# A change to a kernel

A Trainium2 kernel in Tile for eight cores. Each change is traced through the code before it is run; then its result is given, and at the end why.

## The inputs

From the reference program:

~~~python
kernel_name = 'mk_macaron_d1_jaxref_r8_b7d470'
_drawn_inputs = setup_float32
def setup_float32(seed: int=0):
    np.random.seed(seed)
    _w = jnp.asarray
    def _L0_attn_setup():
        import jax, jax.numpy as jnp
        import numpy as np
        B, T, C = (4, 512, 128)
        H = 16
        D = C // H
        W_SCALE = 0.02
        key = jax.random.key(0)
        ks = jax.random.split(key, 9)
        inp = {'x': jax.random.normal(ks[0], (B, T, C), dtype=jnp.float32)}
        for i, nm in enumerate(['q', 'k', 'v', 'o']):
            inp[f'W{nm}'] = jax.random.normal(ks[1 + i], (C, C), dtype=jnp.float32) * W_SCALE
            inp[f'b{nm}'] = jnp.zeros((C,), dtype=jnp.float32)
        return inp
    _L0_attn_in = _L0_attn_setup()
    def _L0_ffn_setup():
        import jax, jax.numpy as jnp
        import numpy as np
        E = 8
        K = 2
        CAP_FACTOR = 1.0
        key = jax.random.key(0)
        k0, k1, k2, k3 = jax.random.split(key, 4)
        B, S, M, H = (4, 256, 128, 512)
        x = jax.random.normal(k0, (B, S, M), jnp.float32)
        wg = jax.random.normal(k1, (M, E), jnp.float32) * 0.02
        w1 = jax.random.normal(k2, (E, M, H), jnp.float32) * 0.02
        b1 = jnp.zeros((E, H), jnp.float32)
        w2 = jax.random.normal(k3, (E, H, M), jnp.float32) * 0.02
        b2 = jnp.zeros((E, M), jnp.float32)
        return {'x': x, 'wg': wg, 'w1': w1, 'b1': b1, 'w2': w2, 'b2': b2}
    _L0_ffn_in = _L0_ffn_setup()
    _d = {'L0_attn_x': _L0_attn_in['x'], 'L0_attn_Wq': _L0_attn_in['Wq'], 'L0_attn_bq': _L0_attn_in['bq'], 'L0_attn_Wk': _L0_attn_in['Wk'], 'L0_attn_bk': _L0_attn_in['bk'], 'L0_attn_Wv': _L0_attn_in['Wv'], 'L0_attn_bv': _L0_attn_in['bv'], 'L0_attn_Wo': _L0_attn_in['Wo'], 'L0_attn_bo': _L0_attn_in['bo'], 'L0_ffn_wg': _L0_ffn_in['wg'], 'L0_ffn_w1': _L0_ffn_in['w1'], 'L0_ffn_b1': _L0_ffn_in['b1'], 'L0_ffn_w2': _L0_ffn_in['w2'], 'L0_ffn_b2': _L0_ffn_in['b2']}
    _x0 = _d['L0_attn_x']
    _d['L0_attn_x'] = jax.random.normal(jax.random.fold_in(jax.random.key(0), 1), (8, 512, 128), dtype=_x0.dtype)
    del _x0
    return _d
def setup_float32(seed=0):
    import zlib
    import numpy as np
    out = dict(_drawn_inputs(seed))
    spreads = {'L0_attn_bq': (0.0, 2.0),
     'L0_attn_bk': (0.0, 2.0),
     'L0_attn_bv': (0.0, 0.369),
     'L0_attn_bo': (0.0, 0.1),
     'L0_ffn_b1': (0.0, 0.381),
     'L0_ffn_b2': (0.0, 0.1)}
    factors = {'L0_attn_Wq': 37.826, 'L0_attn_Wk': 23.844, 'L0_attn_Wv': 8.0}
    for name, (base, spread) in spreads.items():
        noise = np.random.default_rng([zlib.crc32(name.encode()), seed]).standard_normal(out[name].shape)
        drawn = base * np.exp(spread * noise) if base else spread * noise
        out[name] = jnp.asarray(drawn.astype(out[name].dtype))
    for name, factor in factors.items():
        out[name] = (out[name] * factor).astype(out[name].dtype)
    return out
def setup_inputs():
    return {k: jnp.asarray(v).astype(jnp.bfloat16) for k, v in setup_float32(0).items()}
~~~

## The kernel

This version passes the check below.

~~~python
import ml_dtypes
import numpy as np
import concourse.bass as bass
from concourse import mybir
from concourse.kernels.custom_comms.mesh import tile_mesh_allgather_device
BF = mybir.dt.bfloat16
F32 = mybir.dt.float32
ALU = mybir.AluOpType
ACTF = mybir.ActivationFunctionType
AX = mybir.AxisListType
GROUPS = [list(range(8))]
CAP = 1024.0
def input_shard_spec():
    return {"L0_attn_x": (("core_a", "core_b", "hbm"), None, None)}
def bc(ap, axis, n):
    a = ap.unsqueeze(axis)
    shape = list(a.shape)
    shape[axis] = n
    return a.to_broadcast(shape)
def kernel(tc, ins, outs):
    nc = tc.nc
    x, out = ins["L0_attn_x"], outs[0]
    p = np.arange(128)
    ident = np.eye(128)
    lstr = (p[:, None] < p[None, :]).astype(np.float64)
    blk16 = ((p[:, None] // 8) == np.arange(16)[None, :]).astype(np.float64)
    bmask = ((p[:, None] // 8) == (p[None, :] // 8)).astype(np.float64)
    fold = np.eye(128)
    fold[127, :] = -1.0
    fold[:, 127] = 0.0
    ctab = nc.inline_tensor(
        np.concatenate([ident, fold, lstr, bmask, blk16], 1).astype(ml_dtypes.bfloat16), name="ctab"
    )
    lt = np.zeros((8, 8, 128), np.float32)
    for me in range(8):
        lt[me, :me, :] = 1.0
    ltab = nc.inline_tensor(lt.astype(ml_dtypes.bfloat16), name="ltab")
    with (
        tc.sbuf_pool(name="const", bufs=1) as cp,
        tc.sbuf_pool(name="work", bufs=1) as wp,
        tc.sbuf_pool(name="hp", bufs=6) as hp,
        tc.sbuf_pool(name="prp", bufs=4) as prp,
        tc.psum_pool(name="pu", bufs=4) as pu,
        tc.psum_pool(name="py", bufs=2) as py,
        tc.psum_pool(name="pm", bufs=2) as pm,
    ):
        x_bf = cp.tile([128, 4, 128], BF, name="x_bf")
        xr = x[:, :, :].rearrange("b (p j) c -> p (b j) c", p=128)
        ct = cp.tile([128, 528], BF, name="ct")
        wg = cp.tile([128, 8], BF, name="wg")
        w1r = cp.tile([128, 8, 512], BF, name="w1r")
        w1 = cp.tile([128, 8, 512], BF, name="w1")
        w2 = cp.tile([128, 8, 4, 128], BF, name="w2")
        wraw = cp.tile([128, 4, 128], BF, name="wraw")
        w1v = ins["L0_ffn_w1"][:, :, :].rearrange("e c h -> c e h")
        w2v = ins["L0_ffn_w2"][:, :, :].rearrange("e (p k) c -> p e k c", k=4)
        nc.sync.dma_start(out=x_bf[:, 0:2, :], in_=xr[:, 0:2, :])
        nc.scalar.dma_start(out=x_bf[:, 2:4, :], in_=xr[:, 2:4, :])
        nc.sync.dma_start(out=ct[:], in_=ctab[:, :])
        nc.scalar.dma_start(out=wg[:], in_=ins["L0_ffn_wg"][:, :])
        nc.scalar.preload_act_table_set("natural_log_exp_and_others")
        for e in (slice(0, 1), slice(1, 2), slice(2, 4), slice(4, 6), slice(6, 8)):
            nc.sync.dma_start(out=w1r[:, e, :], in_=w1v[:, e, :])
        idn, fld, lst, bm, b16 = ct[:, 0:128], ct[:, 128:256], ct[:, 256:384], ct[:, 384:512], ct[:, 512:528]
        pid = nc.gpsimd.partition_id()
        lme = cp.tile([8, 128], BF, name="lme")
        nc.gpsimd.dma_start(out=lme[:], in_=ltab[bass.ds(pid, 1), :, :].rearrange("o r p -> (o r) p"))
        b2s = cp.tile([8, 128], BF, name="b2s")
        nc.sync.dma_start(out=w1[127:128, :, :], in_=ins["L0_ffn_b1"][:, :].unsqueeze(0))
        nc.sync.dma_start(out=b2s[:], in_=ins["L0_ffn_b2"][:, :])
        nc.sync.dma_start(out=w2[:, 0:2, :, :], in_=w2v[:, 0:2, :, :])
        bkv = cp.tile([2, 256], BF, name="bkv")
        nc.gpsimd.memset(bkv[:, 0:128], 1.0)
        nc.gpsimd.memset(bkv[:, 128:256], 0.0)
        bq2 = cp.tile([2, 128], BF, name="bq2")
        nc.gpsimd.memset(bq2[:], 1.0)
        bo = cp.tile([1, 128], BF, name="bo")
        hold = cp.tile([1, 32], BF, name="hold")
        def late_loads(cnt):
            nc.sync.dma_start(out=hold[:], in_=cnt)
            nc.sync.dma_start(out=w2[:, 2:4, :, :], in_=w2v[:, 2:4, :, :])
            nc.sync.dma_start(out=w2[:, 4:8, :, :], in_=w2v[:, 4:8, :, :])
            for i, n in enumerate("qkvo"):
                nc.sync.dma_start(out=wraw[:, i, :], in_=ins["L0_attn_W" + n][:, :])
            nc.sync.dma_start(out=bkv[0:1, 0:128], in_=ins["L0_attn_bk"][:].unsqueeze(0))
            nc.sync.dma_start(out=bkv[0:1, 128:256], in_=ins["L0_attn_bv"][:].unsqueeze(0))
            nc.sync.dma_start(out=bq2[0:1, :], in_=ins["L0_attn_bq"][:].unsqueeze(0))
            nc.sync.dma_start(out=bo[:], in_=ins["L0_attn_bo"][:].unsqueeze(0))
        junk = cp.tile([128, 512], BF, name="junk")
        nc.vector.memset(junk[:], 1.0)
        one2 = cp.tile([2, 512], BF, name="one2")
        nc.vector.memset(one2[:], 1.0)
        onec = cp.tile([128, 1], BF, name="onec")
        nc.vector.memset(onec[:], 1.0)
        one8 = cp.tile([8, 128], BF, name="one8")
        nc.vector.memset(one8[:], 1.0)
        epsr = cp.tile([1, 8], BF, name="epsr")
        for e in range(8):
            nc.vector.memset(epsr[:, e : e + 1], -1e-7 * e)
        e127 = cp.tile([1, 128], BF, name="e127")
        nc.vector.memset(e127[:], 0.0)
        nc.vector.memset(e127[:, 127:128], 1.0)
        epst = cp.tile([128, 1], F32, name="epst")
        nc.vector.memset(epst[:], 1e-5)
        neg1 = cp.tile([128, 1], F32, name="neg1")
        nc.vector.memset(neg1[:], -1.0)
        H0, H1 = slice(0, 2), slice(2, 4)
        G3, Q2, Q3 = slice(0, 3), slice(2, 3), slice(3, 4)
        UNITS = [(js, e) for js in (H0, Q2, Q3) for e in range(8)]
        xnf = []
        for i in range(2):
            t = wp.tile([128, 4, 128], BF, name="xnf%d" % i)
            nc.gpsimd.memset(t[:, :, 127:128], 1.0)
            xnf.append(t)
        class Norm:
            def __init__(self, xin, xn, tg, ncol):
                self.xin, self.xn, self.tg, self.ncol = xin, xn, tg, ncol
                self.st = wp.tile([128, 4, 6], F32, name="st" + tg)
                self.mv = wp.tile([128, 4, 2], F32, name="mv" + tg)
                self.lg = wp.tile([128, 4], F32, name="lg" + tg)
                self.rs = wp.tile([128, 4], F32, name="rs" + tg)
                self.xt = wp.tile([128, 4, 128], BF, name="xt" + tg)
            def moments(self, js, src=None):
                for j in range(js.start, js.stop):
                    nc.vector.bn_stats(self.st[:, j, :], self.xin[:, j, :] if src is None else src[:, j - js.start, :])
            def scales(self, js):
                for j in range(js.start, js.stop):
                    nc.vector.bn_aggr(self.mv[:, j, :], self.st[:, j, :])
                nc.scalar.activation(self.lg[:, js], self.mv[:, js, 1], ACTF.Ln, bias=epst[:])
                nc.scalar.activation(self.rs[:, js], self.lg[:, js], ACTF.Exp, scale=-0.5)
            def stats(self, js, src=None):
                self.moments(js, src)
                self.scales(js)
            def normalise(self, js, src=None):
                for j in range(js.start, js.stop):
                    x_j = self.xin[:, j, 0 : self.ncol] if src is None else src[:, j - js.start, 0 : self.ncol]
                    nc.vector.tensor_scalar(
                        self.xn[:, j, 0 : self.ncol], x_j,
                        self.mv[:, j, 0:1], self.rs[:, j : j + 1], ALU.subtract, ALU.mult,
                    )
            def transpose(self, js, on_act=False):
                n = js.stop - js.start
                tp = pm.tile([128, n, 128], BF, name="tp", tag="m")
                for j in range(js.start, js.stop):
                    nc.tensor.transpose(tp[:, j - js.start, :], self.xn[:, j, :], idn)
                if on_act:
                    nc.scalar.activation(self.xt[:, js, :], tp[:], ACTF.Copy)
                else:
                    nc.vector.tensor_copy(self.xt[:, js, :], tp[:])
            def apply(self, js, on_act=False):
                self.normalise(js)
                self.transpose(js, on_act)
        class Ffn:
            def __init__(self, xin, nrm, tg, res, dve_relu):
                self.xin, self.xt, self.tg, self.res = xin, nrm.xt, tg, res
                self.w1k = w1[:].rearrange("c e (p k) -> c e k p", k=4)
                self.hs = {}
                self.first = []
                self.dve_relu = dve_relu
                self.ys = {}
                self.mx = wp.tile([128, 4, 8], F32, name="mx" + tg)
                self.acc = wp.tile([128, 4, 128], F32, name="acc" + tg)
                self.lps = None
            def logits(self, js):
                if self.lps is None:
                    self.lps = pm.tile([128, 4, 8], F32, name="lps" + self.tg, tag="m")
                for j in range(js.start, js.stop):
                    nc.tensor.matmul(self.lps[:, j, :], lhsT=self.xt[:, j, :], rhs=wgf[:, 0:8], start=True, stop=False)
                    nc.tensor.matmul(self.lps[:, j, :], lhsT=self.xt[:, j, :], rhs=wgf[:, 8:16], start=False, stop=True)
                for j in range(js.start, js.stop):
                    nc.vector.max(self.mx[:, j, :], self.lps[:, j, :])
            def counts(self):
                tg, mx = self.tg, self.mx
                M = wp.tile([128, 4, 2, 8], BF, name="M" + tg)
                self.M = M
                nc.vector.tensor_tensor(M[:], bc(self.lps[:], 2, 2), bc(mx[:, :, 0:2], 3, 8), ALU.is_equal)
                Mf = M[:].rearrange("p j k e -> p j (k e)")
                self.Mf = Mf
                cps = pm.tile([1, 2, 16], F32, name="cps", tag="m")
                for i in range(2):
                    nc.tensor.matmul(cps[:], lhsT=onec[:], rhs=Mf[:, 2 * i : 2 * i + 2, :], start=(i == 0), stop=(i == 1))
                cnt = wp.tile([1, 32], BF, name="cnt" + tg)
                nc.vector.tensor_copy(cnt[:], cps[:].rearrange("p i f -> p (i f)"))
                every = wp.tile([8, 32], BF, name="every" + tg)
                self.every, self.cnt = every, cnt
                with tc.collective(replica_groups=GROUPS, shared_outs=[every[:]], sems=1) as cc:
                    (recv,) = cc.sems
                    inc = cc.remote_dma_broadcast_einops(
                        every[:], cnt[:], remote_sem=recv, repeat="R p f -> S (R p) f"
                    )
                    cc.wait_inc(recv, inc, acquire=[every[:]])
            def ratio(self):
                tg, mx = self.tg, self.mx
                self.d = wp.tile([128, 4], F32, name="d" + tg)
                self.ex = wp.tile([128, 4], F32, name="ex" + tg)
                nc.vector.tensor_tensor(self.d[:], mx[:, :, 1], mx[:, :, 0], ALU.subtract)
                nc.scalar.activation(self.ex[:], self.d[:], ACTF.Exp)
            def weights(self):
                tg, d, ex = self.tg, self.d, self.ex
                g = wp.tile([128, 4, 2], F32, name="g" + tg)
                nc.vector.tensor_scalar(d[:], ex[:], 1.0, 2.0, ALU.add, ALU.mult)
                nc.vector.reciprocal(g[:, :, 0], d[:])
                nc.vector.tensor_tensor(g[:, :, 1], g[:, :, 0], ex[:], ALU.mult)
                self.MG = wp.tile([128, 4, 2, 8], F32, name="MG" + tg)
                nc.vector.tensor_tensor(self.MG[:], self.M[:], bc(g[:], 3, 8), ALU.mult)
            def positions(self):
                Mf = self.Mf
                self.pos = pm.tile([128, 4, 16], F32, name="pos", tag="m")
                for j in range(4):
                    nc.tensor.matmul(self.pos[:], lhsT=lst, rhs=bc(Mf[:, j, :], 1, 4), start=(j == 0), stop=False)
                for j in range(3):
                    nc.tensor.matmul(self.pos[:, j + 1 : 4, :], lhsT=idn, rhs=bc(Mf[:, j, :], 1, 3 - j), start=False, stop=False)
            def gates(self):
                tg, every, pos = self.tg, self.every, self.pos
                for i in range(2):
                    nc.tensor.matmul(pos[:], lhsT=lme[:], rhs=bc(every[:, 16 * i : 16 * i + 16], 1, 4), start=False, stop=False)
                    nc.tensor.matmul(
                        pos[:, :, 8:16], lhsT=one8[:], rhs=bc(every[:, 16 * i : 16 * i + 8], 1, 4), start=False, stop=(i == 1)
                    )
                V = wp.tile([128, 4, 16], F32, name="V" + tg)
                nc.vector.scalar_tensor_tensor(
                    V[:], pos[:], CAP, self.MG[:].rearrange("p j k e -> p j (k e)"), ALU.is_lt, ALU.mult
                )
                self.G = wp.tile([128, 4, 8], F32, name="G" + tg)
                nc.vector.tensor_tensor(self.G[:], V[:, :, 0:8], V[:, :, 8:16], ALU.add)
                self.Gb = wp.tile([128, 4, 8], BF, name="Gb" + tg)
                nc.vector.tensor_tensor(self.Gb[:], V[:, :, 0:8], V[:, :, 8:16], ALU.add)
            def bias2a(self):
                gtp = pm.tile([8, 4, 128], F32, name="gtp", tag="m")
                for j in range(4):
                    nc.tensor.matmul(gtp[:, j, :], lhsT=self.Gb[:, j, :], rhs=idn, start=True, stop=True)
                self.gt = wp.tile([8, 4, 128], BF, name="gt" + self.tg)
                nc.scalar.activation(self.gt[:], gtp[:], ACTF.Copy)
            def bias2b(self):
                bps = pm.tile([128, 4, 128], F32, name="bps", tag="m")
                for j in range(4):
                    nc.tensor.matmul(bps[:, j, :], lhsT=self.gt[:, j, :], rhs=b2s[:], start=True, stop=True)
                nc.vector.tensor_tensor(self.acc[:], bps[:], self.xin[:], ALU.add)
            def up(self, u):
                js, e = UNITS[u]
                n = js.stop - js.start
                h = hp.tile([128, 4, 128 * n], BF, name="h", tag="h")
                self.hs[u] = h
                rhs = self.xt[:, js, :].rearrange("c j t -> c (j t)")
                kk = 4 // n
                for a in range(n):
                    ps = pu.tile([128, kk, 128 * n], F32, name="ups", tag="u")
                    for k in range(kk):
                        nc.tensor.matmul(ps[:, k, :], lhsT=self.w1k[:, e, kk * a + k, :], rhs=rhs, start=True, stop=True)
                    if a == n - 1 and u in self.dve_relu:
                        nc.vector.tensor_scalar(h[:, kk * a : kk * a + kk, :], ps[:], 0.0, None, ALU.max)
                    else:
                        nc.scalar.activation(h[:, kk * a : kk * a + kk, :], ps[:], ACTF.Relu)
            def down(self, u):
                js, e = UNITS[u]
                n = js.stop - js.start
                y = py.tile([128, n, 128], F32, name="y", tag="y")
                self.ys[u] = y
                for j in range(n):
                    for k in range(4):
                        nc.tensor.matmul(
                            y[:, j, :], lhsT=self.hs[u][:, k, 128 * j : 128 * j + 128], rhs=w2[:, e, k, :],
                            start=(k == 0), stop=(k == 3),
                        )
            def combine(self, u):
                js, e = UNITS[u]
                n = js.stop - js.start
                y = self.ys[u]
                if n == 1 or e >= 6:
                    for i in range(n):
                        j = js.start + i
                        nc.vector.scalar_tensor_tensor(
                            (self.res if e == 7 else self.acc)[:, j, :], y[:, i, :], self.G[:, j, e : e + 1],
                            self.acc[:, j, :], ALU.mult, ALU.add,
                        )
                else:
                    pr = prp.tile([128, n, 128], F32, name="pr", tag="pr")
                    nc.vector.tensor_tensor(pr[:], y[:], bc(self.G[:, js, e], 2, 128), ALU.mult)
                    if u <= 1:
                        self.first.append(pr)
                    else:
                        self.gather(js, pr)
            def gather(self, js, pr):
                nc.gpsimd.tensor_tensor(self.acc[:, js, :], self.acc[:, js, :], pr[:], ALU.add)
            def run(self, n0, hook):
                self.weights()
                self.positions()
                done = 0
                def lower(upto):
                    nonlocal done
                    while done < 24 and done <= upto:
                        self.down(done)
                        if done == 2:
                            self.bias2b()
                            for pr in self.first:
                                self.gather(H0, pr)
                        self.combine(done)
                        hook("down", done)
                        if done == 0:
                            self.bias2a()
                        done += 1
                for u in range(n0, 24):
                    self.up(u)
                    hook("up", u)
                    if u == n0:
                        self.gates()
                    else:
                        lower(min(u - 2 if u < 10 else u - 3, done + 1))
                hook("last", 23)
                lower(23)
        ENG = {mybir.EngineType.SP, mybir.EngineType.PE, mybir.EngineType.Activation, mybir.EngineType.DVE}
        with tc.manual_schedule(engines=ENG):
            def keep_warm(n):
                warm = py.tile([128, 512], F32, name="warm", tag="y")
                for i in range(n):
                    nc.tensor.matmul(warm[:], lhsT=junk[:, 0:128], rhs=junk[:], start=True, stop=True)
            def tick_over(n):
                warm = py.tile([128, 512], F32, name="warm", tag="y")
                for i in range(n):
                    nc.tensor.matmul(warm[:, 0:128], lhsT=junk[:, 0:128], rhs=junk[:, 0:128], start=True, stop=True)
            keep_warm(6)
            n1 = Norm(x_bf, xnf[0], "1", 127)
            n1.stats(H0)
            n1.stats(H1)
            wgp = pm.tile([128, 8], F32, name="wgp", tag="m")
            nc.tensor.matmul(wgp[:], lhsT=e127[:], rhs=epsr[:], start=True, stop=False)
            nc.tensor.matmul(wgp[:], lhsT=fld, rhs=wg[:], start=False, stop=True)
            tick_over(4)
            wgf = cp.tile([128, 16], BF, name="wgf")
            x1 = wp.tile([128, 4, 128], F32, name="x1")
            f1 = Ffn(x_bf, n1, "1", x1, ())
            def fold_w1(e, on_act):
                wps = pm.tile([128, 512], F32, name="wps", tag="m")
                nc.tensor.matmul(wps[:], lhsT=fld, rhs=w1r[:, e, :], start=True, stop=True)
                if on_act:
                    nc.scalar.activation(w1[0:127, e, :], wps[0:127, :], ACTF.Copy)
                else:
                    nc.vector.tensor_copy(w1[0:127, e, :], wps[0:127, :])
            n1.normalise(H0)
            n1.normalise(H1)
            nc.vector.tensor_copy(wgf[:, 0:8], wgp[:])
            nc.vector.tensor_tensor(wgf[:, 8:16], wgp[:], wgf[:, 0:8], ALU.subtract)
            n1.transpose(H0, True)
            tick_over(3)
            fold_w1(0, True)
            n1.transpose(H1)
            tick_over(4)
            f1.logits(H0)
            fold_w1(1, True)
            f1.logits(H1)
            f1.ratio()
            f1.up(0)
            f1.counts()
            late_loads(f1.cnt[:])
            fold_w1(2, False)
            tick_over(4)
            def fold_rest(u):
                if u <= 5:
                    fold_w1(u + 2, False)
            xn2 = wp.tile([128, 4, 128], BF, name="xn2")
            n2 = Norm(x1, xn2, "2", 128)
            xt2 = n2.xt
            fq = wp.tile([128, 512], BF, name="fq")
            eq = wp.tile([128, 512], F32, name="eq")
            rq = wp.tile([128, 512], F32, name="rq")
            fk = wp.tile([128, 4, 128], BF, name="fk")
            ek = wp.tile([128, 4, 128], F32, name="ek")
            rk = wp.tile([128, 4, 128], F32, name="rk")
            vv = wp.tile([128, 4, 144], BF, name="vv")
            nc.gpsimd.memset(vv[:, :, 128:144], 1.0)
            wt = cp.tile([128, 4, 128], BF, name="wt")
            def prep_attn():
                wps = pm.tile([128, 4, 128], BF, name="wtp", tag="m")
                for i in range(4):
                    nc.tensor.transpose(wps[:, i, :], wraw[:, i, :], idn)
                nc.scalar.activation(wt[:], wps[:], ACTF.Copy)
            kq = {}
            def project(js, pools):
                n = js.stop - js.start
                kp, vp, qp = (p.tile([128, n, 128], F32, name="kvq", tag=t) for p, t in pools)
                for i in range(n):
                    nc.tensor.matmul(kp[:, i, :], lhsT=one2[:, 0:128], rhs=bkv[:, 0:128], start=(i == 0), stop=False)
                    nc.tensor.matmul(vp[:, i, :], lhsT=one2[:, 0:128], rhs=bkv[:, 128:256], start=(i == 0), stop=False)
                nc.tensor.matmul(qp[:], lhsT=bq2[:], rhs=one2[:, 0 : 128 * n], start=True, stop=False)
                kq[js.start] = kp, vp, qp[:].rearrange("c j t -> c (j t)")
            def project2(js):
                kp, vp, qp = kq[js.start]
                for w, y in ((1, kp), (2, vp)):
                    for j in range(js.start, js.stop):
                        nc.tensor.matmul(
                            y[:, j - js.start, :], lhsT=xt2[:, j, :], rhs=wt[:, w, :], start=False, stop=(j == js.stop - 1)
                        )
                nc.tensor.matmul(qp, lhsT=wt[:, 0, :], rhs=xt2[:, js, :].rearrange("c j t -> c (j t)"), start=False, stop=True)
            def phi_k1(js):
                kp, vp, qp = kq[js.start]
                nc.vector.tensor_scalar(rk[:, js, :], kp[:], 1.0, None, ALU.min)
                nc.scalar.activation(ek[:, js, :], rk[:, js, :], ACTF.Exp, bias=neg1[:])
            def phi_k2(js):
                nc.vector.tensor_tensor(fk[:, js, :], ek[:, js, :], kq[js.start][0][:], ALU.max)
            def copy_v(js):
                nc.scalar.activation(vv[:, js, 0:128], kq[js.start][1][:], ACTF.Copy)
            def phi_q1(js):
                qp = kq[js.start][2]
                ts = slice(128 * js.start, 128 * js.stop)
                nc.scalar.activation(rq[:, ts], qp, ACTF.Relu, bias=1.0, scale=-1.0)
            def phi_qe(js):
                ts = slice(128 * js.start, 128 * js.stop)
                nc.scalar.activation(eq[:, ts], rq[:, ts], ACTF.Exp, scale=-1.0)
            def phi_q2(js):
                ts = slice(128 * js.start, 128 * js.stop)
                nc.vector.tensor_tensor(fq[:, ts], eq[:, ts], kq[js.start][2], ALU.max)
            spun = {}
            def spin(n):
                if "t" not in spun:
                    spun["t"] = pm.tile([128, 512], F32, name="spun", tag="m")
                for i in range(n):
                    nc.tensor.matmul(spun["t"][:, 0:128], lhsT=junk[:, 0:128], rhs=junk[:, 0:128], start=True, stop=True)
            x1h = wp.tile([128, 4, 128], BF, name="x1h")
            x1l = wp.tile([128, 4, 128], BF, name="x1l")
            def split(js):
                nc.gpsimd.tensor_copy(x1h[:, js, :], x1[:, js, :])
                nc.gpsimd.tensor_tensor(x1l[:, js, :], x1[:, js, :], x1h[:, js, :], ALU.subtract)
            def hook1(what, u):
                if what == "up":
                    if u <= 5:
                        fold_w1(u + 2, False)
                    if u == 8:
                        prep_attn()
                    if u == 11:
                        n2.normalise(H0)
                    if u == 13:
                        n2.transpose(H0)
                    if u == 20:
                        n2.normalise(Q2)
                    if u == 22:
                        n2.transpose(Q2)
                elif what == "down":
                    if u == 7:
                        n2.stats(H0)
                    if u == 15:
                        n2.stats(Q2)
                    if u == 22:
                        phi_k1(G3)
                        copy_v(G3)
                        phi_q1(G3)
                        split(G3)
                else:
                    project(G3, ((pu, "u"), (pu, "u"), (pu, "u")))
                    project2(G3)
            aps = {}
            def out_bias(js):
                aps[js.start] = py.tile([128, 2, 128], F32, name="aps", tag="y")
                y = aps[js.start][:]
                nc.tensor.matmul(y, lhsT=idn, rhs=x1h[:, js, :], start=True, stop=False)
                nc.tensor.matmul(y, lhsT=idn, rhs=x1l[:, js, :], start=False, stop=False)
                for i in range(2):
                    nc.tensor.matmul(y[:, i, :], lhsT=one2[0:1, 0:128], rhs=bo[:], start=False, stop=False)
            f1.run(1, hook1)
            n2.stats(Q3)
            phi_k2(G3)
            phi_qe(G3)
            spin(14)
            out_bias(H0)
            n2.normalise(Q3)
            phi_q2(G3)
            project(Q3, ((pu, "u"), (pu, "u"), (pu, "u")))
            n2.transpose(Q3, True)
            split(Q3)
            spin(5)
            project2(Q3)
            phi_k1(Q3)
            copy_v(Q3)
            phi_k2(Q3)
            phi_q1(Q3)
            phi_qe(Q3)
            out_bias(H1)
            spin(6)
            kv = pm.tile([128, 144], F32, name="kv", tag="m")
            for j in range(4):
                nc.tensor.matmul(kv[:], lhsT=fk[:, j, :], rhs=vv[:, j, :], start=(j == 0), stop=(j == 3))
            kvm = wp.tile([128, 144], BF, name="kvm")
            nc.vector.tensor_tensor(kvm[:], kv[:], ct[:, 384:528], ALU.mult)
            phi_q2(Q3)
            spin(4)
            o = wp.tile([128, 4, 128], BF, name="o")
            den = wp.tile([128, 4, 16], F32, name="den")
            rden = wp.tile([128, 4, 16], F32, name="rden")
            ot = wp.tile([128, 4, 128], BF, name="ot")
            x2 = wp.tile([128, 4, 128], F32, name="x2")
            n3 = Norm(x2, xnf[1], "3", 127)
            x3 = wp.tile([128, 4, 128], BF, name="x3")
            f2 = Ffn(x2, n3, "3", x3, ())
            nps = {}
            def numden(js):
                nps[js.start] = pu.tile([128, 2, 144], F32, name="nps", tag="u")
                for i in range(2):
                    j = js.start + i
                    nc.tensor.matmul(
                        nps[js.start][:, i, :], lhsT=fq[:, 128 * j : 128 * j + 128], rhs=kvm[:],
                        start=True, stop=True,
                    )
            def divide(js):
                np_ = nps[js.start]
                nc.vector.tensor_scalar(den[:, js, :], np_[:, :, 128:144], 1e-6, None, ALU.max)
                nc.vector.reciprocal(rden[:, js, :], den[:, js, :])
                nc.vector.tensor_tensor(
                    o[:, js, :].rearrange("p j (h e) -> p j h e", h=16),
                    np_[:, :, 0:128].rearrange("p j (h e) -> p j h e", h=16),
                    bc(rden[:, js, :], 3, 8),
                    ALU.mult,
                )
            def turn(js):
                otp = pm.tile([128, 2, 128], BF, name="otp", tag="m")
                for i in range(2):
                    nc.tensor.transpose(otp[:, i, :], o[:, js.start + i, :], idn)
                nc.scalar.activation(ot[:, js, :], otp[:], ACTF.Copy)
            def out_proj(js):
                for i in range(2):
                    nc.tensor.matmul(
                        aps[js.start][:, i, :], lhsT=ot[:, js.start + i, :], rhs=wt[:, 3, :], start=False, stop=(i == 1)
                    )
            def norm3(js):
                n3.normalise(js, aps[js.start])
                nc.scalar.activation(x2[:, js, :], aps[js.start][:], ACTF.Copy)
            numden(H0)
            numden(H1)
            divide(H0)
            spin(8)
            turn(H0)
            divide(H1)
            spin(5)
            out_proj(H0)
            n3.stats(H0, aps[0])
            turn(H1)
            spin(4)
            out_proj(H1)
            n3.moments(H1, aps[2])
            norm3(H0)
            n3.scales(H1)
            spin(12)
            n3.transpose(H0, True)
            norm3(H1)
            spin(5)
            f2.logits(H0)
            f2.up(0)
            f2.up(1)
            n3.transpose(H1)
            f2.logits(H1)
            f2.ratio()
            f2.up(2)
            f2.counts()
            spun.clear()
            ov = out[:, :, :].rearrange("r (p j) c -> p r j c", p=128)
            def send(js):
                n = js.stop - js.start
                got = cp.tile([128, 8, 128 * n], BF, name="got%d" % js.start)
                tile_mesh_allgather_device(
                    tc, got[:], x3[:, js, :].rearrange("p j c -> p (j c)"), "R p f -> S p R f", replica_groups=GROUPS
                )
                nc.sync.dma_start(out=ov[:, :, js, :], in_=got[:].rearrange("p r (j c) -> p r j c", j=n))
            def hook2(what, u):
                if what == "down" and u == 7:
                    send(H0)
                if what == "down" and u == 15:
                    send(Q2)
            f2.run(3, hook2)
            send(Q3)
~~~

## The check

Each version is built for the chip and then run in the instruction-level simulator with its race detector on. The run must end, and the outputs must be finite and agree with the reference within bounds. A version can fail by a data race, a semaphore race, a deadlock, NaN or inf, wrong values, a read of memory that it has not written, or a refusal by the build. The simulator fills memory that was never written with NaN and refuses most reads of bytes that still belong to an earlier tile. Tile gives a tile its slot at its first write; tiles of one tag take their slots in the order in which the code first writes them, while other ready work may be reordered; a deadlock over slots is found when the kernel is built. The race detector takes semaphore waits and drains, with what follows from them, as order. Queue order serves between TensorE's matmuls and transposes, except in the row-tile case below; on another engine it does not order a compute instruction's write after an earlier compute instruction's read, whatever the distance. It also counts as data races, when nothing orders them, two engines on one PSUM bank and 32-partition quadrant, reads included; two matmuls from different row tiles of one tiling mode into one bank and quadrant; and two Pool instructions in which different Q7 cores both read or both write the same 16 partitions, the cores being counted from each operand's start partition. A wait on an engine's compute instruction covers its earlier compute instructions. Most reads of SBUF or PSUM bytes last written under another tensor's name are refused, padding included.

## Change 1, to the kernel above

~~~diff
--- before.py
+++ after.py
@@ -305,7 +305,7 @@
                     if u == n0:
                         self.gates()
                     else:
-                        lower(min(u - 2 if u < 10 else u - 3, done + 1))
+                        lower(min(u - 2 if u < 9 or u > 21 else u - 3, done + 1))
                 hook("last", 23)
                 lower(23)
         ENG = {mybir.EngineType.SP, mybir.EngineType.PE, mybir.EngineType.Activation, mybir.EngineType.DVE}
@@ -394,18 +394,18 @@
             def phi_k1(js):
                 kp, vp, qp = kq[js.start]
                 nc.vector.tensor_scalar(rk[:, js, :], kp[:], 1.0, None, ALU.min)
+            def phi_ke(js):
                 nc.scalar.activation(ek[:, js, :], rk[:, js, :], ACTF.Exp, bias=neg1[:])
             def phi_k2(js):
                 nc.vector.tensor_tensor(fk[:, js, :], ek[:, js, :], kq[js.start][0][:], ALU.max)
             def copy_v(js):
                 nc.scalar.activation(vv[:, js, 0:128], kq[js.start][1][:], ACTF.Copy)
             def phi_q1(js):
-                qp = kq[js.start][2]
                 ts = slice(128 * js.start, 128 * js.stop)
-                nc.scalar.activation(rq[:, ts], qp, ACTF.Relu, bias=1.0, scale=-1.0)
+                nc.vector.tensor_scalar(rq[:, ts], kq[js.start][2], 1.0, None, ALU.min)
             def phi_qe(js):
                 ts = slice(128 * js.start, 128 * js.stop)
-                nc.scalar.activation(eq[:, ts], rq[:, ts], ACTF.Exp, scale=-1.0)
+                nc.scalar.activation(eq[:, ts], rq[:, ts], ACTF.Exp, bias=neg1[:])
             def phi_q2(js):
                 ts = slice(128 * js.start, 128 * js.stop)
                 nc.vector.tensor_tensor(fq[:, ts], eq[:, ts], kq[js.start][2], ALU.max)
@@ -427,26 +427,26 @@
                     if u == 8:
                         prep_attn()
                     if u == 11:
+                        n2.scales(H0)
+                    if u == 13:
                         n2.normalise(H0)
-                    if u == 13:
+                    if u == 15:
                         n2.transpose(H0)
-                    if u == 20:
+                    if u == 19:
+                        n2.scales(Q2)
+                    if u == 21:
                         n2.normalise(Q2)
-                    if u == 22:
+                    if u == 23:
                         n2.transpose(Q2)
                 elif what == "down":
                     if u == 7:
-                        n2.stats(H0)
+                        n2.moments(H0)
+                        split(H0)
                     if u == 15:
-                        n2.stats(Q2)
-                    if u == 22:
-                        phi_k1(G3)
-                        copy_v(G3)
-                        phi_q1(G3)
-                        split(G3)
+                        n2.moments(Q2)
+                        split(Q2)
                 else:
                     project(G3, ((pu, "u"), (pu, "u"), (pu, "u")))
-                    project2(G3)
             aps = {}
             def out_bias(js):
                 aps[js.start] = py.tile([128, 2, 128], F32, name="aps", tag="y")
@@ -456,20 +456,27 @@
                 for i in range(2):
                     nc.tensor.matmul(y[:, i, :], lhsT=one2[0:1, 0:128], rhs=bo[:], start=False, stop=False)
             f1.run(1, hook1)
-            n2.stats(Q3)
-            phi_k2(G3)
-            phi_qe(G3)
-            spin(14)
+            n2.moments(Q3)
+            project2(G3)
+            n2.scales(Q3)
+            phi_k1(G3)
+            phi_ke(G3)
+            spin(10)
             out_bias(H0)
             n2.normalise(Q3)
-            phi_q2(G3)
-            project(Q3, ((pu, "u"), (pu, "u"), (pu, "u")))
             n2.transpose(Q3, True)
             split(Q3)
-            spin(5)
+            phi_q1(G3)
+            phi_qe(G3)
+            phi_k2(G3)
+            copy_v(G3)
+            project(Q3, ((pm, "m"), (pu, "u"), (pu, "u")))
+            spin(2)
             project2(Q3)
             phi_k1(Q3)
+            phi_ke(Q3)
             copy_v(Q3)
+            phi_q2(G3)
             phi_k2(Q3)
             phi_q1(Q3)
             phi_qe(Q3)
@@ -519,8 +526,7 @@
                     nc.tensor.matmul(
                         aps[js.start][:, i, :], lhsT=ot[:, js.start + i, :], rhs=wt[:, 3, :], start=False, stop=(i == 1)
                     )
-            def norm3(js):
-                n3.normalise(js, aps[js.start])
+            def keep_x2(js):
                 nc.scalar.activation(x2[:, js, :], aps[js.start][:], ACTF.Copy)
             numden(H0)
             numden(H1)
@@ -530,25 +536,27 @@
             divide(H1)
             spin(5)
             out_proj(H0)
+            turn(H1)
             n3.stats(H0, aps[0])
-            turn(H1)
             spin(4)
             out_proj(H1)
             n3.moments(H1, aps[2])
-            norm3(H0)
+            n3.normalise(H0, aps[0])
+            spin(10)
+            n3.transpose(H0, True)
             n3.scales(H1)
-            spin(12)
-            n3.transpose(H0, True)
-            norm3(H1)
-            spin(5)
+            spin(4)
             f2.logits(H0)
             f2.up(0)
+            n3.normalise(H1, aps[2])
             f2.up(1)
             n3.transpose(H1)
             f2.logits(H1)
             f2.ratio()
             f2.up(2)
             f2.counts()
+            keep_x2(H0)
+            keep_x2(H1)
             spun.clear()
             ov = out[:, :, :].rearrange("r (p j) c -> p r j c", p=128)
             def send(js):
~~~

### Trace

1. The hunks, in order.
 - `lower(...)`: the lag of `down` behind `up` becomes 2 below u = 9 and above 21, else 3. This touches tags `h`, `y`, `u` in both FFNs.
 - `phi_k1` loses its Exp to a new `phi_ke`. `phi_q1` becomes a VectorE min into `rq`, and `phi_qe` takes `bias=neg1[:]`.
 - `hook1`: `stats` is split into `moments` and `scales`, the up-hooks are later, and `split` is done by H0 and Q2. The `down` 22 block is gone, and so is `project2(G3)` in "last".
 - After `f1.run`: a new order, with Q3's `kp` now in `(pm, "m")`.
 - `norm3` becomes `keep_x2`, called after `f2.counts()`. The n3 steps are reordered.

2. Lowering, f1 (n0 = 1). u=1 runs `gates`. u=2 gives min(0,1), so down 0; u=3 gives down 1; u=8 gives down 6, so done = 7. u=9 gives min(6,8) = 6, nothing. u=10 gives down 7, u=18 gives down 15, u=21 gives down 18. u=22 gives min(20,20), so downs 19 and 20. u=23 gives min(21,22), so down 21. The tail runs 22 and 23. At most four `h` tiles await their `down`, against `bufs=6`. For f2 (n0 = 3): u=4 gives min(2,1), so downs 0 and 1; u=5 gives 2 and 3; u=6 gives 4; from there the sequence is f1's. All 24 units are lowered once. Every `down` is followed by its `combine` before the next `down`, so two `y` slots serve.

3. Do the n2 steps still find their inputs? `combine(7)` writes x1 for H0 at u=10, and `moments(H0)` follows in the hook. `scales(H0)` is in the u=11 up-hook, normalise in 13, transpose in 15. For Q2, down 15 falls at u=18, and `hook("up", u)` comes before `lower`, so `scales(Q2)` at u=19 follows it. Normalise is at 21, transpose at 23. Q3: `n2.moments(Q3)` comes after `f1.run`, then `n2.scales(Q3)`, `n2.normalise(Q3)`, `n2.transpose(Q3, True)`. All of `mv`, `rs`, `xn2`, `xt2` are written before being read.

4. `split`: H0, Q2 and Q3 together cover columns 0 to 3 of `x1h` and `x1l`. `out_bias(H0)` reads 0:2, written after down 7. `out_bias(H1)` reads 2:4 and stands after `split(Q3)`. GpSimd touches only SBUF here, and all operands start at partition 0, so each Q7 core keeps its own 16 partitions. `split(H0)` reads x1, which depends on `combine(7)`, which reads `acc` after every H0 `gather`. No cycle with the `pr` slots arises.

5. The arithmetic of q. Before: exp(-relu(1-q)). Now: exp(min(q,1)-1). Since -relu(1-q) = min(q,1)-1, both are equal up to rounding. `neg1` is F32 [128,1], set to -1. The `tensor_scalar` has one PSUM input and an SBUF output, legal on VectorE. `kq[...][2]` is [128, 128n] and `rq[:, ts]` has width 128(js.stop-js.start): 384 for G3, 128 for Q3. For k, both `phi_k1` calls have a `phi_ke` after them and before `phi_k2`, so `ek` is written first.

6. G3's accumulation. `project(G3)` in "last" begins the three banks: for kp and vp the i=0 matmul has `start`, i=1 and 2 find clear bits and overwrite; qp's one matmul has `start`. `project2(G3)` now comes after downs 22 and 23, which write `y` banks only, so G3's bits survive. Its inputs are `wt` (u=8) and `xt2[:, 0:3]` (u=23 at the latest). All readers (`phi_k1`, `phi_k2`, `phi_q1`, `phi_q2`, `copy_v`) stand after `project2(G3)`.

7. Can the `u` tag deadlock? Four slots. G3's kp, vp, qp hold three; the fourth frees with the last relu of `up(23)`. By `project(Q3)`, kp's last reader `phi_k2(G3)` and vp's `copy_v(G3)` are already issued. G3's qp is still wanted by `phi_q2(G3)`, which now stands after `project(Q3)`. Q3 asks for two `u` tiles, vp and qp: 1 + 2 = 3 of 4. With three `u` tiles it would also be 4 of 4. `numden` takes two after `copy_v(Q3)`, `phi_q2(G3)` and `phi_q2(Q3)` have released theirs.

8. Can the `m` tag deadlock? Two slots. `spun` is first written at `spin(10)` and lives until its last spin. The other slot goes to `tp` of `n2.transpose(Q3, True)`, released by the ScalarE copy, then to Q3's `kp`. Is any `m` tile written between Q3's `kp` and its last reader `phi_k2(Q3)`? Only `spun`, through `spin(2)`, and that already owns its slot. `kv` comes after `phi_k2(Q3)`, then each `otp` and the `tp` of n3 H0 one by one. `spun`'s last spin is the `spin(4)` before `f2.logits(H0)`. After it `lps` takes one slot, `tp` of H1 the other, then `cps` follows `tp`. Never three live.

9. The `y` tag: `aps[0]` and `aps[2]` own both slots until `keep_x2`. Between `out_bias(H1)` and `keep_x2(H1)` nothing asks for `y`: `f2.up` uses `u`, `spin` uses `m`. The first `f2.down` is inside `f2.run`, after both copies.

10. n3. `n3.stats(H0, aps[0])`, then `normalise(H0, aps[0])`; `moments(H1, aps[2])`, `scales(H1)`, `normalise(H1, aps[2])`, `transpose(H1)`. The order holds. `x2` is read only by `bias2b` through `self.xin[:]`, during `f2.run`; n3 always passes `src`. So late `keep_x2` writes are in time. VectorE and ScalarE both read an `aps` bank: a read-read pair that the PSUM page of the Trainium skill counts as a collision. Tile orders any same-bank pair of two engines within one tensor, so the ScalarE copy waits for the normalise. In `kp` and `qp` the only engine readers are now on VectorE, and `vp` is read by ScalarE alone.

11. Feature order: `phi_qe(G3)` precedes `phi_q2(G3)`; `fk` and `vv` for all four j precede `kv`; `phi_q2(Q3)` precedes `numden`. Exp, Ln, Relu and Copy were already used under the preloaded set; no new function appears.

12. Weighing. No unwritten read, slot cycle or altered value was found. The riskiest new access is Q3's `kp` in the `m` pool beside the long-lived `spun`. It is closed by `phi_k2(Q3)` standing before the first `kv` matmul. The late `phi_q2(G3)` fits in the four `u` slots. The forecast is a pass.

Verdict before the run: it passes the check (chance of passing: 90 in 100).

### Result

The version passed the check.

## Why change 1 passed

A near version read memory that it had not written, or went out of bounds:

~~~text
concourse.bass_interp.WorkerFailure: Worker process crashed during simulation: 1 (exit code 1), 2 (exit code 1), 3 (exit code 1), 4 (exit code 1), 5 (exit code 1), 6 (exit code 1), 7 (exit code 1), 8 (exit code 1)
Worker 1 raised RuntimeError: Attempt to read data for sbuf tensor st2_301 (id: 45) accessed memory that's uninitialized
(The other workers' errors are in this exception's `raised`, and on stderr.)
~~~

From that version to this one:

~~~diff
--- before.py
+++ after.py
@@ -427,9 +427,9 @@
                     if u == 8:
                         prep_attn()
-                    if u == 10:
+                    if u == 11:
                         n2.scales(H0)
-                    if u == 12:
+                    if u == 13:
                         n2.normalise(H0)
-                    if u == 14:
+                    if u == 15:
                         n2.transpose(H0)
                     if u == 19:
~~~

The nearest break is the hand-placed order of `hook1` against `lower`. In `run`, each trip calls `self.up(u)`, then `hook("up", u)`, and only then `lower(...)`.

With the new lag, u=9 gives min(6, 8) with `done` already 7, so nothing is lowered. u=10 gives 7, so `down(7)`, `combine(7)` and `n2.moments(H0)` come at the end of trip 10. The earlier lag, 2 below u=10, lowered 7 in trip 9. `scales(H0)` begins with `nc.vector.bn_aggr(self.mv[:, j, :], self.st[:, j, :])`, so as an up-hook it must stand in trip 11 or later; `if u == 11:` puts it there.

The near version had `if u == 10:`. Its up-hook ran before that trip's `lower`, so `bn_aggr` read `st2` before any `bn_stats` wrote it: "sbuf tensor st2_301 ... uninitialized". The message names the tensor, not the instruction, but the `bn_aggr` in `scales` is the only reader of `st` in the code, and of the three `scales` calls on `n2` only the H0 one stood ahead of its `bn_stats`.

The rule that decides comes from the message and the code's order: a read placed ahead of the only write has no earlier writer to wait for. The moves of normalise from 12 to 13 and transpose from 14 to 15 were not run apart from this one.

On a chip. No chip run of this version is shown, and a pass in the simulator leaves that open.

The trace in hindsight. Step 3 decided it: down 7 at u=10, then `scales(H0)` "in the u=11 up-hook", with the hook placed before `lower`. Step 2 supplied the trip numbers, and they recount correctly. Step 12 named Q3's `kp` in the `m` pool as the riskiest access; the near run shows the `scales(H0)` trip as the place that did break, which step 3 had closed. The pass settles, for the simulator, the doubts about the `u`, `m` and `y` slots in steps 7 to 9 and the late `keep_x2` of step 10.

To carry over. When a software-pipeline lag and the trip-numbered hooks change together, recompute the trip in which each producer is lowered, and check whether the consumer's hook in that same trip is called before or after the lowering.
